# Local attention block: reordered per-tile work on ScalarE, VectorE and TensorE, a double-buffered square buffer, and a new split of probability scaling

A Trainium2 kernel in raw Bass, reviewed for correctness before it was run.

## The reference

~~~python
import numpy as np
import jax
import jax.numpy as jnp
def _softmax(x, axis=-1):
    return jax.nn.softmax(x, axis=axis)
def _gelu(x):
    return jax.nn.gelu(x, approximate=True)
def _silu(x):
    return jax.nn.silu(x)
def _sigmoid(x):
    return jax.nn.sigmoid(x)
def _layernorm(x, axis=-1, eps=1e-05):
    m = jnp.mean(x, axis=axis, keepdims=True)
    v = jnp.var(x, axis=axis, keepdims=True)
    return (x - m) / jnp.sqrt(v + eps)
def _scatter_add(tgt, idx, src, axis=0):
    return tgt.at[idx].add(src)
def _segment_sum(src, seg, n):
    return jax.ops.segment_sum(src, seg, n)
kernel_name = 'mk_prb_d1_jaxref_r8_c470a9'
def setup_inputs(seed: int=0):
    np.random.seed(seed)
    _w = jnp.asarray
    def _L0_attn_setup():
        import jax, jax.numpy as jnp
        import numpy as np
        N_HEADS = 16
        D_MODEL = 128
        D_HEAD = 64
        MAX_SEQ_LEN = 128
        def _pos_bias(rel_pos_bias, T):
            i = jnp.arange(T)[:, None]
            j = jnp.arange(T)[None, :]
            idx = jnp.clip(MAX_SEQ_LEN - 1 - (i - j), 0, MAX_SEQ_LEN - 1)
            bias = rel_pos_bias[:, idx]
            return jnp.where((j <= i)[None], bias, 0.0)
        key = jax.random.key(seed)
        ks = jax.random.split(key, 7)
        std = np.sqrt(2.0 / (D_MODEL + D_HEAD)).astype(np.float32)
        hd = N_HEADS * D_HEAD
        Wq = jax.random.normal(ks[0], (D_MODEL, hd), jnp.float32) * std
        Wk = jax.random.normal(ks[1], (D_MODEL, hd), jnp.float32) * std
        Wv = jax.random.normal(ks[2], (D_MODEL, hd), jnp.float32) * std
        Wo = jax.random.normal(ks[3], (hd, D_MODEL), jnp.float32) * (1.0 / np.sqrt(hd))
        bo = jnp.zeros((D_MODEL,), jnp.float32)
        rel_pos_bias = jax.random.normal(ks[4], (N_HEADS, MAX_SEQ_LEN), jnp.float32) * 0.02
        x = jax.random.normal(ks[5], (4, 128, D_MODEL), jnp.float32)
        return {'x': x, 'Wq': Wq, 'Wk': Wk, 'Wv': Wv, 'Wo': Wo, 'bo': bo, 'rel_pos_bias': rel_pos_bias}
    _L0_attn_in = _L0_attn_setup()
    def _L0_ffn_setup():
        import jax, jax.numpy as jnp
        import numpy as np
        DIM = 128
        DEPTH = 2
        HEADS = 8
        DIM_HEAD = 64
        WINDOW = 64
        INNER = HEADS * DIM_HEAD
        HID = int(DIM * 4 * 2 / 3)
        B, N = (2, 1024)
        QK_SCALE = 8.0
        def shift_token(t):
            t1, t2 = jnp.split(t, 2, axis=-1)
            t2 = jnp.pad(t2, ((0, 0), (1, 0), (0, 0)))[:, :-1]
            return jnp.concatenate([t1, t2], axis=-1)
        def l2norm(t):
            return t / jnp.clip(jnp.linalg.norm(t, axis=-1, keepdims=True), 1e-12)
        def rotate_half(x):
            x1, x2 = jnp.split(x, 2, axis=-1)
            return jnp.concatenate([-x2, x1], axis=-1)
        def rotary_xpos(q, k):
            n = q.shape[-2]
            half_idx = jnp.arange(0, DIM_HEAD, 2, dtype=jnp.float32)
            inv_freq = 1.0 / 10000.0 ** (half_idx / DIM_HEAD)
            t = jnp.arange(n, dtype=jnp.float32)
            freqs = t[:, None] * inv_freq[None, :]
            freqs = jnp.concatenate([freqs, freqs], axis=-1)
            base = (half_idx + 0.4 * DIM_HEAD) / (1.4 * DIM_HEAD)
            power = (t - n // 2) / float(WINDOW // 2)
            scale = base[None, :] ** power[:, None]
            scale = jnp.concatenate([scale, scale], axis=-1)
            cos, sin = (jnp.cos(freqs), jnp.sin(freqs))
            q = q * cos * scale + rotate_half(q) * sin * scale
            k = k * cos / scale + rotate_half(k) * sin / scale
            return (q, k)
        def local_attention(q, k, v):
            b, h, n, d = q.shape
            w = n // WINDOW
            bq = q.reshape(b, h, w, WINDOW, d) * QK_SCALE
            bk = k.reshape(b, h, w, WINDOW, d)
            bv = v.reshape(b, h, w, WINDOW, d)
            def look_around(t):
                p = jnp.pad(t, ((0, 0), (0, 0), (1, 0), (0, 0), (0, 0)))
                return jnp.concatenate([p[:, :, :w], p[:, :, 1:]], axis=3)
            bk, bv = (look_around(bk), look_around(bv))
            bt = jnp.arange(n).reshape(w, WINDOW)
            btp = jnp.pad(bt, ((1, 0), (0, 0)), constant_values=-1)
            btk = jnp.concatenate([btp[:w], btp[1:]], axis=1)
            sim = jnp.einsum('bhwid,bhwjd->bhwij', bq, bk)
            i = bt[:, :, None]
            j = btk[:, None, :]
            mask = (i < j) | (i > j + WINDOW) | (j == -1)
            sim = jnp.where(mask, -jnp.finfo(sim.dtype).max, sim)
            attn = jax.nn.softmax(sim, axis=-1)
            out = jnp.einsum('bhwij,bhwjd->bhwid', attn, bv)
            return out.reshape(b, h, n, d)
        def _layer(x, wqkv, qs, ksc, wo, lg, lb, w1, b1, w2, b2):
            b, n, _ = x.shape
            h = shift_token(x)
            qkv = h @ wqkv
            q, k, v = jnp.split(qkv, 3, axis=-1)
            to_heads = lambda t: t.reshape(b, n, HEADS, DIM_HEAD).transpose(0, 2, 1, 3)
            q, k, v = (to_heads(q), to_heads(k), to_heads(v))
            q = l2norm(q) * qs
            k = l2norm(k) * ksc
            q, k = rotary_xpos(q, k)
            o = local_attention(q, k, v)
            o = o.transpose(0, 2, 1, 3).reshape(b, n, INNER)
            x = x + o @ wo
            h = shift_token(x)
            mu = h.mean(-1, keepdims=True)
            var = h.var(-1, keepdims=True)
            h = (h - mu) / jnp.sqrt(var + 1e-05) * lg + lb
            h = h @ w1 + b1
            a, g = jnp.split(h, 2, axis=-1)
            h = a * jax.nn.gelu(g, approximate=False)
            x = x + h @ w2 + b2
            return x
        key = jax.random.key(seed)
        ks = jax.random.split(key, 6)
        return {'x': jax.random.normal(ks[0], (B, N, DIM), jnp.float32), 'wqkv': jax.random.normal(ks[1], (DEPTH, DIM, 3 * INNER), jnp.float32) * 0.02, 'q_scale': jnp.ones((DEPTH, DIM_HEAD), jnp.float32), 'k_scale': jnp.ones((DEPTH, DIM_HEAD), jnp.float32), 'wo': jax.random.normal(ks[2], (DEPTH, INNER, DIM), jnp.float32) * 0.02, 'ln_g': jnp.ones((DEPTH, DIM), jnp.float32), 'ln_b': jnp.zeros((DEPTH, DIM), jnp.float32), 'w1': jax.random.normal(ks[3], (DEPTH, DIM, 2 * HID), jnp.float32) * 0.02, 'b1': jnp.zeros((DEPTH, 2 * HID), jnp.float32), 'w2': jax.random.normal(ks[4], (DEPTH, HID, DIM), jnp.float32) * 0.02, 'b2': jnp.zeros((DEPTH, DIM), jnp.float32)}
    _L0_ffn_in = _L0_ffn_setup()
    _d = {'L0_attn_x': _L0_attn_in['x'], 'L0_attn_Wq': _L0_attn_in['Wq'], 'L0_attn_Wk': _L0_attn_in['Wk'], 'L0_attn_Wv': _L0_attn_in['Wv'], 'L0_attn_Wo': _L0_attn_in['Wo'], 'L0_attn_bo': _L0_attn_in['bo'], 'L0_attn_rel_pos_bias': _L0_attn_in['rel_pos_bias'], 'L0_ffn_wqkv': _L0_ffn_in['wqkv'], 'L0_ffn_q_scale': _L0_ffn_in['q_scale'], 'L0_ffn_k_scale': _L0_ffn_in['k_scale'], 'L0_ffn_wo': _L0_ffn_in['wo'], 'L0_ffn_ln_g': _L0_ffn_in['ln_g'], 'L0_ffn_ln_b': _L0_ffn_in['ln_b'], 'L0_ffn_w1': _L0_ffn_in['w1'], 'L0_ffn_b1': _L0_ffn_in['b1'], 'L0_ffn_w2': _L0_ffn_in['w2'], 'L0_ffn_b2': _L0_ffn_in['b2']}
    _x0 = _d['L0_attn_x']
    _d['L0_attn_x'] = jax.random.normal(jax.random.fold_in(jax.random.key(seed), 1), (16, 512, 128), dtype=_x0.dtype)
    del _x0
    return _d
def reference(L0_attn_x, L0_attn_Wq, L0_attn_Wk, L0_attn_Wv, L0_attn_Wo, L0_attn_bo, L0_attn_rel_pos_bias, L0_ffn_wqkv, L0_ffn_q_scale, L0_ffn_k_scale, L0_ffn_wo, L0_ffn_ln_g, L0_ffn_ln_b, L0_ffn_w1, L0_ffn_b1, L0_ffn_w2, L0_ffn_b2):
    def _L0_attn_ref(x, Wq, Wk, Wv, Wo, bo, rel_pos_bias):
        import jax, jax.numpy as jnp
        import numpy as np
        N_HEADS = 16
        D_MODEL = 128
        D_HEAD = 64
        MAX_SEQ_LEN = 128
        def _pos_bias(rel_pos_bias, T):
            i = jnp.arange(T)[:, None]
            j = jnp.arange(T)[None, :]
            idx = jnp.clip(MAX_SEQ_LEN - 1 - (i - j), 0, MAX_SEQ_LEN - 1)
            bias = rel_pos_bias[:, idx]
            return jnp.where((j <= i)[None], bias, 0.0)
        B, T, _ = x.shape
        H, dh = (N_HEADS, D_HEAD)
        q = (x @ Wq).reshape(B, T, H, dh).transpose(0, 2, 1, 3)
        k = (x @ Wk).reshape(B, T, H, dh).transpose(0, 2, 1, 3)
        v = (x @ Wv).reshape(B, T, H, dh).transpose(0, 2, 1, 3)
        logits = jnp.einsum('bhqd,bhkd->bhqk', q, k)
        i = jnp.arange(T)[:, None]
        j = jnp.arange(T)[None, :]
        causal = jnp.where(j > i, -jnp.inf, 0.0)
        logits = logits + causal[None, None] + _pos_bias(rel_pos_bias, T)[None]
        logits = logits / dh
        probs = jax.nn.softmax(logits, axis=-1)
        out = jnp.einsum('bhqk,bhkd->bhqd', probs, v)
        out = out.transpose(0, 2, 1, 3).reshape(B, T, H * dh)
        return out @ Wo + bo
    def _L0_ffn_ref(x, wqkv, q_scale, k_scale, wo, ln_g, ln_b, w1, b1, w2, b2):
        import jax, jax.numpy as jnp
        import numpy as np
        DIM = 128
        DEPTH = 2
        HEADS = 8
        DIM_HEAD = 64
        WINDOW = 64
        INNER = HEADS * DIM_HEAD
        HID = int(DIM * 4 * 2 / 3)
        B, N = (2, 1024)
        QK_SCALE = 8.0
        def shift_token(t):
            t1, t2 = jnp.split(t, 2, axis=-1)
            t2 = jnp.pad(t2, ((0, 0), (1, 0), (0, 0)))[:, :-1]
            return jnp.concatenate([t1, t2], axis=-1)
        def l2norm(t):
            return t / jnp.clip(jnp.linalg.norm(t, axis=-1, keepdims=True), 1e-12)
        def rotate_half(x):
            x1, x2 = jnp.split(x, 2, axis=-1)
            return jnp.concatenate([-x2, x1], axis=-1)
        def rotary_xpos(q, k):
            n = q.shape[-2]
            half_idx = jnp.arange(0, DIM_HEAD, 2, dtype=jnp.float32)
            inv_freq = 1.0 / 10000.0 ** (half_idx / DIM_HEAD)
            t = jnp.arange(n, dtype=jnp.float32)
            freqs = t[:, None] * inv_freq[None, :]
            freqs = jnp.concatenate([freqs, freqs], axis=-1)
            base = (half_idx + 0.4 * DIM_HEAD) / (1.4 * DIM_HEAD)
            power = (t - n // 2) / float(WINDOW // 2)
            scale = base[None, :] ** power[:, None]
            scale = jnp.concatenate([scale, scale], axis=-1)
            cos, sin = (jnp.cos(freqs), jnp.sin(freqs))
            q = q * cos * scale + rotate_half(q) * sin * scale
            k = k * cos / scale + rotate_half(k) * sin / scale
            return (q, k)
        def local_attention(q, k, v):
            b, h, n, d = q.shape
            w = n // WINDOW
            bq = q.reshape(b, h, w, WINDOW, d) * QK_SCALE
            bk = k.reshape(b, h, w, WINDOW, d)
            bv = v.reshape(b, h, w, WINDOW, d)
            def look_around(t):
                p = jnp.pad(t, ((0, 0), (0, 0), (1, 0), (0, 0), (0, 0)))
                return jnp.concatenate([p[:, :, :w], p[:, :, 1:]], axis=3)
            bk, bv = (look_around(bk), look_around(bv))
            bt = jnp.arange(n).reshape(w, WINDOW)
            btp = jnp.pad(bt, ((1, 0), (0, 0)), constant_values=-1)
            btk = jnp.concatenate([btp[:w], btp[1:]], axis=1)
            sim = jnp.einsum('bhwid,bhwjd->bhwij', bq, bk)
            i = bt[:, :, None]
            j = btk[:, None, :]
            mask = (i < j) | (i > j + WINDOW) | (j == -1)
            sim = jnp.where(mask, -jnp.finfo(sim.dtype).max, sim)
            attn = jax.nn.softmax(sim, axis=-1)
            out = jnp.einsum('bhwij,bhwjd->bhwid', attn, bv)
            return out.reshape(b, h, n, d)
        def _layer(x, wqkv, qs, ksc, wo, lg, lb, w1, b1, w2, b2):
            b, n, _ = x.shape
            h = shift_token(x)
            qkv = h @ wqkv
            q, k, v = jnp.split(qkv, 3, axis=-1)
            to_heads = lambda t: t.reshape(b, n, HEADS, DIM_HEAD).transpose(0, 2, 1, 3)
            q, k, v = (to_heads(q), to_heads(k), to_heads(v))
            q = l2norm(q) * qs
            k = l2norm(k) * ksc
            q, k = rotary_xpos(q, k)
            o = local_attention(q, k, v)
            o = o.transpose(0, 2, 1, 3).reshape(b, n, INNER)
            x = x + o @ wo
            h = shift_token(x)
            mu = h.mean(-1, keepdims=True)
            var = h.var(-1, keepdims=True)
            h = (h - mu) / jnp.sqrt(var + 1e-05) * lg + lb
            h = h @ w1 + b1
            a, g = jnp.split(h, 2, axis=-1)
            h = a * jax.nn.gelu(g, approximate=False)
            x = x + h @ w2 + b2
            return x
        for l in range(DEPTH):
            x = _layer(x, wqkv[l], q_scale[l], k_scale[l], wo[l], ln_g[l], ln_b[l], w1[l], b1[l], w2[l], b2[l])
        return x
    x = L0_attn_x
    xn = _layernorm(x, axis=-1)
    x = x + _L0_attn_ref(xn, L0_attn_Wq, L0_attn_Wk, L0_attn_Wv, L0_attn_Wo, L0_attn_bo, L0_attn_rel_pos_bias) + _L0_ffn_ref(xn, L0_ffn_wqkv, L0_ffn_q_scale, L0_ffn_k_scale, L0_ffn_wo, L0_ffn_ln_g, L0_ffn_ln_b, L0_ffn_w1, L0_ffn_b1, L0_ffn_w2, L0_ffn_b2)
    return x
_drawn_inputs = setup_inputs
def setup_inputs(seed=0):
    import zlib
    import numpy as np
    out = dict(_drawn_inputs(seed))
    spreads = {'L0_attn_bo': (0.0, 0.8),
     'L0_ffn_q_scale': (1.0, 0.6),
     'L0_ffn_k_scale': (1.0, 0.6),
     'L0_ffn_ln_g': (1.0, 0.6),
     'L0_ffn_ln_b': (0.0, 0.8),
     'L0_ffn_b1': (0.0, 0.8),
     'L0_ffn_b2': (0.0, 0.436)}
    factors = {'L0_attn_Wq': 4.413,
     'L0_attn_Wk': 4.458,
     'L0_attn_rel_pos_bias': 64.0,
     'L0_ffn_wqkv': 3.735,
     'L0_ffn_wo': 3.735,
     'L0_ffn_w1': 6.182,
     'L0_ffn_w2': 6.092}
    for name, (base, spread) in spreads.items():
        noise = np.random.default_rng([zlib.crc32(name.encode()), seed]).standard_normal(out[name].shape)
        drawn = base * np.exp(spread * noise) if base else spread * noise
        out[name] = jnp.asarray(drawn.astype(out[name].dtype))
    for name, factor in factors.items():
        out[name] = (out[name] * factor).astype(out[name].dtype)
    return out
~~~

## The kernel before

This version passed the check below.

Parts that the change does not touch are left out, as marked.

~~~python
import numpy as np
import concourse.bass as bass
from concourse import mybir
from contextlib import ExitStack
F32 = mybir.dt.float32
F32R = mybir.dt.float32r
ALU = mybir.AluOpType
ACT = mybir.ActivationFunctionType
AX = mybir.AxisListType
P = 128
B, T, D = 16, 512, 128
TT = T // P
NT = B * TT
H, DH = 16, 64
HP = H // 2
HD = H * DH
NREL = 128
EXT = 384
NEG = -1.0e30
LN_EPS = 1e-5
FH = 8
FI = FH * DH
FC = FI // P
WIN = 64
KEYS = P + WIN
HID = 341
CH = [128, 128, 85]
DEPTH = 2
LOFF = [0, 128, 384, 768]
LSZ = 1280
POFF = [0, 512, 896, 1152]
RING = 4
LAG = 2
# ... lines 34 to 37 left out
AHEAD = {13: ["XT"], 14: ["V0", "V1"], 15: ["G0", "V2", "V3"]}
START = [n for g in sorted(AHEAD) for n in AHEAD[g]]
# ... lines 40 to 105 left out
def causal_attention(nc, c, x, Wq, Wk, Wv, Wo, bo, rel, out, ext_dram):
    xf, ident, bank = c["xf"], c["ident"], c["bank"]
    with ExitStack() as ctx:
        def sb(name, shape, dt=F32):
            return ctx.enter_context(nc.sbuf_tensor(name, shape, dt))
        def sem(name):
            return ctx.enter_context(nc.semaphore(name))
# ... lines 113 to 127 left out
        L = sb("L", [P, RING, LSZ])
# ... lines 129 to 131 left out
        PT = sb("PT", [P, 2, LSZ])
# ... lines 133 to 313 left out
        def _(dve):
# ... lines 315 to 357 left out
            def slot(b, g, par):
# ... lines 359 to 361 left out
                def logits(i):
# ... lines 363 to 368 left out
                    nc.vector.tensor_tensor_reduce(
                        out=L[:, g % RING, LOFF[i]:LOFF[i] + (i + 1) * P], in0=ps_scores[i % 2][:, 0:(i + 1) * P],
                        in1=bias_tab[:, g, T - (i + 1) * P:T], scale=-1.0 / DH, scalar=3.0e38,
                        op0=ALU.add, op1=ALU.min, accum_out=nmax[:, g % RING, i:i + 1]).then_inc(s_L, 1)
                def probs(j):
                    if tail is None:
                        return
# ... lines 376 to 379 left out
                    nc.vector.tensor_copy(PT[:, h % 2, POFF[j]:POFF[j] + T - j * P],
                                          ps_probsT[j % 2][:, 0:T - j * P]).then_inc(s_TE, 1)
                probs(0)
                logits(0)
                head = lagging(b, g, par, 1)
# ... lines 385 to 393 left out
                logits(1)
                probs(1)
                logits(2)
                for n in items[0:1]:
                    if n[0][0] in "XG":
                        low_part(*n)
                probs(2)
                logits(3)
                probs(3)
                for n in items[1:]:
                    if n[0][0] in "XG":
# ... lines 405 to 416 left out
        def _(pe):
# ... lines 418 to 427 left out
            for k in range(4):
                if k >= 2:
                    pe.wait_ge(s_mlo, k - 1)
                for n in range(4):
                    h = 8 * (k // 2) + 2 * n + k % 2
                    r, o = DH * (h % 2), (h // 2) * P
                    last = nc.tensor.matmul(ps_probsT[k % 2][:, n * P:n * P + P], wqT[r:r + DH, o:o + P],
                                            wkT[r:r + DH, o:o + P], start=True, stop=True)
                last.then_inc(s_m, 1)
            def product(out, a, b, start=True, stop=True):
# ... lines 438 to 469 left out
            def slot(b, g, par):
# ... lines 471 to 482 left out
                def transposes(j):
# ... lines 484 to 492 left out
                    last.then_inc(s_T, 1)
                def values(j, head):
                    if head is None:
                        return
                    hb, h, _ = head
                    r = DH * (h % 2)
                    pe.wait_ge(s_TE, at(hb, 4 * H, 4 * h + j + 1))
                    if j == 0 and h % 2 == 0:
                        pe.wait_ge(s_Ol, at(hb, HP, h // 2))
                    if j == 0 and h % 8 == 0:
                        pe.wait_ge(s_ihi, item_count(hb, "V3" if h == 0 else "V7"))
                    nc.tensor.matmul(ps_heads[r:r + DH, j * P:T], v[:, j, h * DH:h * DH + DH],
                                     PT[:, h % 2, POFF[j]:POFF[j] + T - j * P], start=(j == 0),
                                     stop=(j == TT - 1)).then_inc(s_PV, 1)
# ... lines 507 to 517 left out
                transposes(0)
                values(2, lagging(b, g, par, LAG + 1))
                values(3, lagging(b, g, par, LAG + 1))
                scores(0)
                scores(1)
# ... lines 523 to 525 left out
                scores(2)
                values(0, tail)
                transposes(2)
                y_share()
                values(1, tail)
                scores(3)
                transposes(3)
# ... lines 533 to 576 left out
def load_attention_weights(eng, c, d, l, s):
    def row(a):
        return a[bass.ds(l, 1), :].to_broadcast([P, DH])
    eng.dma_start(c["wqkv"][:], d["wqkv"][bass.ds(l, 1), :, :].squeeze(0)).then_inc(s, 16)
    eng.dma_start(c["wo4"][:], d["wo"][bass.ds(l, 1), :, :].squeeze(0).rearrange("(c p) n -> p c n", p=P)).then_inc(s, 16)
    eng.dma_start(c["qk_scale"][:, 0, :], row(d["q_scale"])).then_inc(s, 16)
    eng.dma_start(c["qk_scale"][:, 1, :], row(d["k_scale"])).then_inc(s, 16)
def local_attention(nc, c, d, l, w):
    xf, ident, bank, hs, sem = c["xf"], c["ident"], c["bank"], c["hs"], w["attn"]
    ps_q, ps_k, ps_v, ps_s, ps_t, ps_o = bank[0], bank[1], bank[2], bank[3:5], bank[5:7], bank[7]
    hT_hi, hT_lo, w_hi, w_lo = w["hT_hi"], w["hT_lo"], w["w_hi"], w["w_lo"]
    sq, ssq, rn, rq8 = w["sq"], w["ssq"], w["rn"], w["rq8"]
    qa, qb, ka, kb = w["qa"], w["qb"], w["ka"], w["kb"]
    qr, kr, qT, kT, v, L, nmax, rsum, rinv, PT, OT = (w[n] for n in (
# ... lines 591 to 600 left out
        tb, tt = tile
        cols = KEYS if tt > 0 else P
        eng.wait_ge(sem["PT_done"], at(tb, 4 * TT, 4 * tt + k + 1))
        eng.wait_ge(sem["pv_done"], at(tb, 4 * TT, 4 * tt + k - 3))
        copy(PT[:, k, :, 0:cols], ps_t[k % 2][:, 0:2 * KEYS].rearrange("p (a k) -> p a k", a=2)[:, :, 0:cols],
             *how).then_inc(sem[f"PT_out{k}"], 1)
    @block.sync
    def _(sp):
        def slot(b, t):
            if not (isinstance(b, int) and b == 0):
                sp.wait_ge(sem["hT_done"], at(b, TT, t - TT + 1))
            load_shifted(sp, hs, xf, b, t, sem[f"hs{t}"])
        tile_slots(sp, slot, lag=0)
        s = sem["weights"]
        sp.dma_start(c["w1"][:], d["w1"][bass.ds(l, 1), :, :].squeeze(0)).then_inc(s, 16)
        sp.dma_start(c["w2"][:, 0:2, :], d["w2"][bass.ds(l, 1), 0:2 * P, :].squeeze(0).rearrange("(c p) n -> p c n", p=P)).then_inc(s, 16)
        sp.dma_start(c["w2"][0:CH[2], 2, :], d["w2"][bass.ds(l, 1), 2 * P:HID, :].squeeze(0)).then_inc(s, 16)
        sp.dma_start(c["w2"][CH[2]:CH[2] + 1, 2, :], d["b2"][bass.ds(l, 1), :]).then_inc(s, 16)
        with nc.allow_non_contiguous_dma(reason="a few columns, once a layer"):
            sp.dma_start(c["ln"][:, 0:1], d["ln_g"][bass.ds(l, 1), :].rearrange("l p -> p l")).then_inc(s, 16)
            sp.dma_start(c["ln"][:, 1:2], d["ln_b"][bass.ds(l, 1), :].rearrange("l p -> p l")).then_inc(s, 16)
            for part in range(2):
                for j in range(3):
                    o = part * HID + j * P
                    sp.dma_start(c["b1"][0:CH[j], part * 3 + j:part * 3 + j + 1],
                                 d["b1"][bass.ds(l, 1), o:o + CH[j]].rearrange("l p -> p l")).then_inc(s, 16)
        sp.wait_ge(s, 16 * 12)
    ACT_HEADS = 6
    @block.gpsimd
    def _(pool):
        for n in w["mlp"].values():
            pool.sem_clear(n)
        for k in range(4):
            nc.gpsimd.tensor_tensor(tab[:, :, k, :], w["rope"][:, :, k, :],
                                    c["qk_scale"][:, k // 2, :].unsqueeze(1).to_broadcast([P, TT, DH]),
                                    ALU.mult).then_inc(sem["tab"], 1)
        def halves(a, r):
            return a.rearrange("p (h r e) -> p h r e", h=FH, r=2)[:, :, r, :]
        def slot(b, t):
            two, four = tile_back(b, t, 2), tile_back(b, t, 4)
            if four is not None:
                tb, tt = four
                lo = first_key(tt)
                n = FH - ACT_HEADS
                pool.wait_ge(sem["rinv"], at(tb, TT, tt + 1))
                o = WIN + ACT_HEADS * KEYS
                a = L[:, tt % 2, o:o + n * KEYS].rearrange("p (h k) -> p h k", h=n)[:, :, lo:KEYS]
                nc.gpsimd.tensor_tensor(a, a, rinv[:, tt % 2, ACT_HEADS:FH].unsqueeze(2).to_broadcast([P, n, KEYS - lo]),
                                        ALU.mult).then_inc(sem["probs_pool"], 1)
            if two is not None:
                tb, tt = two
                r = tt % 2
                pool.wait_ge(sem["qab"], at(tb, TT, tt + 1))
                pool.wait_ge(sem["qT_done"], at(tb, TT, tt))
                for s in range(2):
                    nc.gpsimd.tensor_tensor(halves(qr[:], s), halves(qa[:, r, :], s), halves(qb[:, r, :], 1 - s),
                                            ALU.add).then_inc(sem["qr"], 1)
                pool.wait_ge(sem["kab"], at(tb, TT, tt + 1))
                pool.wait_ge(sem["kT_done"], at(tb, TT, tt))
                for s in range(2):
                    nc.gpsimd.tensor_tensor(halves(kr[:], s), halves(ka[:, r, :], s), halves(kb[:, r, :], 1 - s),
                                            ALU.add).then_inc(sem["k_rotated"], 1)
                pool.wait_ge(sem["ssq"], at(tb, TT, tt + 1))
                nc.gpsimd.tensor_tensor(rn[:, r, :], ssq[:, r, :], w["mhalf"][:], ALU.pow).then_inc(sem["rn"], 1)
                pool.wait_ge(sem["rn"], at(tb, TT, tt + 1))
                pool.wait_ge(sem["k_rotated"], at(tb, 2 * TT, 2 * tt + 2))
                kr3 = kr[:].rearrange("p (h e) -> p h e", h=FH)
                nc.gpsimd.tensor_tensor(kr3, kr3, rn[:, r, FH:2 * FH].unsqueeze(2).to_broadcast([P, FH, DH]),
                                        ALU.mult).then_inc(sem["kr"], 1)
                pool.wait_ge(sem["logits"], at(tb, 8 * TT, 8 * (tt - 1)))
                pool.sem_inc(w["gate_pool"], 1)
                nc.gpsimd.tensor_scalar(rq8[:, r, :], rn[:, r, 0:FH], -8.0, 1.0, ALU.mult, ALU.mult).then_inc(sem["rq8"], 1)
        tile_slots(pool, slot)
    @block.scalar
    def _(act):
        def slot(b, t):
            now, one, two, three, four, five = (tile_back(b, t, k) for k in range(6))
            if five is not None:
                xb, xt = five
                act.wait_ge(sem["pv_done"], at(xb, 4 * TT, 4 * xt + 4))
                act.wait_ge(sem["wo_done"], at(xb, TT, xt))
                nc.scalar.activation(OT[:], ps_o[:].rearrange("p (c q) -> p c q", c=FC), ACT.Copy).then_inc(sem["OT_out"], 1)
            if three is not None:
                ob, ot = three
                act.wait_ge(sem["qT_done"], at(ob, TT, ot + 1))
                act.wait_ge(sem["scores"], at(ob, 8 * TT, 8 * ot))
                nc.scalar.activation(qT[:], ps_t[0][:], ACT.Copy).then_inc(sem["qT_out"], 1)
                act.wait_ge(sem["kT_done"], at(ob, TT, ot + 1))
                nc.scalar.activation(kT[:, :, ot * P:ot * P + P], ps_t[1][:].rearrange("p (c k) -> p c k", c=FC),
                                     ACT.Copy).then_inc(sem["kT_out"], 1)
            def probs(h):
                if four is None:
                    return
                tb, tt = four
                act.wait_ge(sem["rinv"], at(tb, TT, tt + 1))
                a = Lh(tt % 2, h, first_key(tt), KEYS)
                nc.scalar.activation(a, a, ACT.Copy, scale=rinv[:, tt % 2, h:h + 1]).then_inc(sem["probs_act"], 1)
            def exps(h):
                if three is None:
                    return
                act.wait_ge(sem["logits"], at(ob, 8 * TT, 8 * ot + h + 1))
                a = Lh(ot % 2, h, first_key(ot), KEYS)
                nc.scalar.activation(a, a, ACT.Exp, bias=nmax[:, ot % 2, h:h + 1], scale=-1.0,
                                     accum_out=rsum[:, ot % 2, h:h + 1]).then_inc(sem["exp"], 1)
            def square(k):
                if one is None:
                    return
                ib, it = one
                act.wait_ge(sem["qk_done"], at(ib, 2 * TT, 2 * it + k + 1))
                act.wait_ge(sem["ssq"], at(ib, TT, it))
                nc.scalar.activation(sq[:, k, :], (ps_q, ps_k)[k][:], ACT.Square).then_inc(sem["sq"], 1)
            probs(0)
            probs(1)
            square(0)
            exps(0)
            probs(2)
            probs(3)
            square(1)
            exps(1)
            if two is not None:
                vb, vt = two
                act.wait_ge(sem["v_done"], at(vb, TT, vt + 1))
                act.wait_ge(sem["pv_done"], at(vb, 4 * TT, 4 * (vt - 2)))
                nc.scalar.activation(v[:, vt, :], ps_v[:], ACT.Copy).then_inc(sem["v_out"], 1)
            exps(2)
            probs(4)
            probs(5)
            exps(3)
            if four is not None:
                evacuate_PT(act, nc.scalar.activation, four, 1, (ACT.Copy,))
            exps(4)
            exps(5)
            exps(6)
            exps(7)
            if now is not None:
                act.wait_ge(sem["hT_done"], at(b, TT, t + 1))
                nc.scalar.activation(hT_hi[:, t % 2, :], ps_t[0][:, 0:P], ACT.Copy).then_inc(sem["hT_hi"], 1)
        tile_slots(act, slot)
    @block.vector
    def _(dve):
        def gate():
            dve.sem_inc(w["gate_dve"], 1)
        nc.vector.tensor_copy(w_hi[:], c["wqkv"][:]).then_inc(sem["w_hi"], 1)
        dve.wait_ge(sem["w_hi"], 1)
        nc.vector.tensor_tensor(w_lo[:], c["wqkv"][:], w_hi[:].bitcast(F32), ALU.subtract).then_inc(sem["w_lo"], 1)
        dve.wait_ge(sem["tab"], 4)
        def slot(b, t):
            now, one, two, three, four, five = (tile_back(b, t, k) for k in range(6))
            def logits(h):
                if three is None:
                    return
                ob, ot = three
                lo = first_key(ot)
                dve.wait_ge(sem["scores"], at(ob, 8 * TT, 8 * ot + h + 1))
                if h == 0:
                    dve.wait_ge(sem["PT_done"], at(ob, 4 * TT, 4 * (ot - 1)))
                    dve.wait_ge(sem["rq8"], at(ob, TT, ot + 1))
                gate()
                nc.vector.tensor_tensor_reduce(out=Lh(ot % 2, h, lo, KEYS), in0=ps_s[h % 2][:, lo:KEYS], in1=mask[:, lo:KEYS],
                                               scale=rq8[:, ot % 2, h:h + 1], scalar=3.0e38, op0=ALU.add, op1=ALU.min,
                                               accum_out=nmax[:, ot % 2, h:h + 1]).then_inc(sem["logits"], 1)
            def table_product(k):
                if one is None:
                    return
                ib, it = one
                src, dst = (ps_q, ps_k)[k // 2], (qa, qb, ka, kb)[k]
                if k % 2 == 0:
                    dve.wait_ge(sem["sq"], at(ib, 2 * TT, 2 * it + 1 + k // 2))
                    dve.wait_ge(sem[("qr", "k_rotated")[k // 2]], at(ib, 2 * TT, 2 * (it - 1)))
                ins = nc.vector.tensor_tensor(dst[:, it % 2, :].rearrange("p (h e) -> p h e", h=FH),
                                              src[:].rearrange("p (h e) -> p h e", h=FH),
                                              tab[:, it, k, :].unsqueeze(1).to_broadcast([P, FH, DH]), ALU.mult)
                if k % 2 == 1:
                    ins.then_inc(sem[("qab", "kab")[k // 2]], 1)
            def sums():
                if one is None:
                    return
                ib, it = one
                dve.wait_ge(sem["sq"], at(ib, 2 * TT, 2 * it + 2))
                nc.vector.tensor_reduce(w["ssum"][:], sq[:].rearrange("p k (h e) -> p (k h) e", e=DH), AX.X,
                                        ALU.add).then_inc(sem["ssum"], 1)
                dve.wait_ge(sem["ssum"], at(ib, TT, it + 1))
                dve.wait_ge(sem["rn"], at(ib, TT, it - 1))
                nc.vector.tensor_scalar(ssq[:, it % 2, :], w["ssum"][:], 1.0e-24, None, ALU.max).then_inc(sem["ssq"], 1)
            def probsT(k):
                if four is not None:
                    evacuate_PT(dve, nc.vector.tensor_copy, four, k)
            if four is not None:
                tb, tt = four
                dve.wait_ge(sem["exp"], at(tb, 8 * TT, 8 * tt + 8))
                nc.vector.reciprocal(rinv[:, tt % 2, :], rsum[:, tt % 2, :]).then_inc(sem["rinv"], 1)
            table_product(0)
            logits(0)
            logits(1)
            table_product(1)
            if five is not None:
                xb, xt = five
                dve.wait_ge(sem["wo_done"], at(xb, TT, xt + 1))
                a = xf[:, bass.ds(xb * TT + xt, 1), :].squeeze(1)
                nc.vector.tensor_tensor(a, ps_o[:, 0:D], a, ALU.add).then_inc(sem["x_out"], 1)
            probsT(0)
            logits(2)
            logits(3)
            table_product(2)
            logits(4)
            logits(5)
            probsT(2)
            table_product(3)
            logits(6)
            logits(7)
            probsT(3)
            sums()
            if now is not None:
                dve.wait_ge(sem["hT_hi"], at(b, TT, t + 1))
                nc.vector.tensor_tensor(hT_lo[:, t % 2, :], ps_t[0][:, 0:P], hT_hi[:, t % 2, :].bitcast(F32),
                                        ALU.subtract).then_inc(sem["hT_lo"], 1)
        tile_slots(dve, slot)
    @block.tensor
    def _(pe):
        pe.wait_ge(sem["w_lo"], 1)
        def slot(b, t):
            now, one, two, three, four, five = (tile_back(b, t, k) for k in range(6))
            def project(k, ps):
                ib, it = one
                col = slice(k * FI, k * FI + FI)
                nc.tensor.matmul(ps[:], hT_hi[:, it % 2, :], w_hi[:, col], start=True, stop=False)
                nc.tensor.matmul(ps[:], hT_lo[:, it % 2, :], w_hi[:, col], start=False, stop=False)
                return nc.tensor.matmul(ps[:], hT_hi[:, it % 2, :], w_lo[:, col], start=False, stop=True)
            def scores(h):
                if three is None:
                    return
                ob, ot = three
                k, r = h // 2, DH * (h % 2)
                if h == 0:
                    pe.wait_ge(sem["qT_out"], at(ob, TT, ot + 1))
                    pe.wait_ge(sem["kT_out"], at(ob, TT, ot + 1))
                pe.wait_ge(sem["logits"], at(ob, 8 * TT, 8 * ot + h - 1))
                lo = first_key(ot)
                nc.tensor.matmul(ps_s[h % 2][:, lo:KEYS], qT[r:r + DH, k, :],
                                 kT[r:r + DH, k, ot * P - WIN + lo:ot * P + P], start=True, stop=True).then_inc(sem["scores"], 1)
            def transposes(k):
                if four is None:
                    return
                tb, tt = four
                if 2 * k < ACT_HEADS:
                    pe.wait_ge(sem["probs_act"], at(tb, ACT_HEADS * TT, ACT_HEADS * tt + 2 * k + 2))
                else:
                    pe.wait_ge(sem["probs_pool"], at(tb, TT, tt + 1))
# ... lines 849 to 852 left out
                elif five is not None:
                    pe.wait_ge(sem[f"PT_out{k + 2}"], at(five[0], TT, five[1] + 1))
                ps = ps_t[k % 2]
                for a in range(2):
                    h = 2 * k + a
                    last = nc.tensor.transpose(ps[:, a * KEYS:a * KEYS + P], Lh(tt % 2, h, WIN, KEYS), ident[:])
                    if tt > 0:
                        last = nc.tensor.transpose(ps[:, a * KEYS + P:a * KEYS + KEYS], Lh(tt % 2, h, -WIN, WIN)[0:WIN],
                                                   ident[0:WIN, 0:WIN])
                last.then_inc(sem["PT_done"], 1)
            def values(k):
                if four is None:
                    return
                tb, tt = four
                if k == 0:
                    pe.wait_ge(sem["v_out"], at(tb, TT, tt + 1))
                    if five is not None:
                        pe.wait_ge(sem["x_out"], at(five[0], TT, five[1] + 1))
                pe.wait_ge(sem[f"PT_out{k}"], at(tb, TT, tt + 1))
                for a in range(2):
                    h, r = 2 * k + a, DH * a
                    last = nc.tensor.matmul(ps_o[r:r + DH, k * P:k * P + P], v[:, tt, h * DH:h * DH + DH],
                                            PT[:, k, a, 0:P], start=True, stop=(tt == 0))
                    if tt > 0:
                        last = nc.tensor.matmul(ps_o[r:r + DH, k * P:k * P + WIN], v[WIN:P, tt - 1, h * DH:h * DH + DH],
                                                PT[WIN:P, k, a, P:KEYS], start=False, stop=True)
                last.then_inc(sem["pv_done"], 1)
            if three is not None:
                ob, ot = three
                if one is not None:
                    pe.wait_ge(sem["hT_lo"], at(one[0], TT, one[1] + 1))
                elif five is not None:
                    pe.wait_ge(sem["PT_out2"], at(five[0], TT, five[1] + 1))
                pe.wait_ge(sem["qr"], at(ob, 2 * TT, 2 * ot + 2))
                for k in range(FC):
                    last = nc.tensor.transpose(ps_t[0][:, k * P:k * P + P], qr[:, k * P:k * P + P], ident[:])
                last.then_inc(sem["qT_done"], 1)
                if five is not None:
                    pe.wait_ge(sem["PT_out3"], at(five[0], TT, five[1] + 1))
                pe.wait_ge(sem["kr"], at(ob, TT, ot + 1))
                for k in range(FC):
                    last = nc.tensor.transpose(ps_t[1][:, k * P:k * P + P], kr[:, k * P:k * P + P], ident[:])
                last.then_inc(sem["kT_done"], 1)
            if one is not None:
                ib, it = one
                pe.wait_ge(sem["hT_lo"], at(ib, TT, it + 1))
                pe.wait_ge(sem["qab"], at(ib, TT, it))
                project(0, ps_q).then_inc(sem["qk_done"], 1)
                pe.wait_ge(sem["kab"], at(ib, TT, it))
                project(1, ps_k).then_inc(sem["qk_done"], 1)
            scores(0)
            scores(1)
            if five is not None:
                xb, xt = five
                pe.wait_ge(sem["OT_out"], at(xb, TT, xt + 1))
                for k in range(FC):
                    last = nc.tensor.matmul(ps_o[:, 0:D], OT[:, k, :], c["wo4"][:, k, :], start=(k == 0), stop=(k == FC - 1))
                last.then_inc(sem["wo_done"], 1)
            transposes(0)
            scores(2)
            scores(3)
            transposes(1)
            values(0)
            scores(4)
            scores(5)
            transposes(2)
            values(1)
            scores(6)
            scores(7)
            transposes(3)
            values(2)
            if now is not None:
                pe.wait_ge(sem[f"hs{t}"], at(b, shifted_count(t), shifted_count(t)))
                if three is not None:
                    pe.wait_ge(sem["qT_out"], at(three[0], TT, three[1] + 1))
                if four is not None:
                    pe.wait_ge(sem["PT_out2"], at(four[0], TT, four[1] + 1))
                nc.tensor.transpose(ps_t[0][:, 0:P], hs[:, t, :], ident[:]).then_inc(sem["hT_done"], 1)
            if one is not None:
                pe.wait_ge(sem["v_out"], at(ib, TT, it))
                project(2, ps_v).then_inc(sem["v_done"], 1)
            values(3)
        tile_slots(pe, slot)
    block_ctx.__exit__(None, None, None)
def gated_mlp(nc, c, d, l, w):
    xf, ident, bank, hs, sem = c["xf"], c["ident"], c["bank"], c["hs"], w["mlp"]
    ps_g, ps_a, ps_t, ps_y = bank[0:3], bank[3:6], bank[6], bank[7]
    stats, mv, ve, rstd, hn, hT, G, Hh = (w[n] for n in ("stats", "mv", "ve", "rstd", "hn", "mT", "G", "Hh"))
    block_ctx = nc.Block()
    block = block_ctx.__enter__()
    @block.sync
    def _(sp):
        load_attention_weights(sp, c, d, 1 - l, sem["weights"])
        def slot(b):
            for t in range(TT):
                if not (isinstance(b, int) and b == 0):
                    sp.wait_ge(sem["hn"], at(b, TT, t - TT + 1))
                load_shifted(sp, hs, xf, b, t, sem[f"hs{t}"])
        slot(0)
        with sp.Fori(1, B) as b:
            slot(b)
        sp.wait_ge(sem["weights"], 64)
    @block.gpsimd
    def _(pool):
        for n in w["attn"].values():
            pool.sem_clear(n)
        with pool.Fori(0, B) as b:
# ... lines 960 to 962 left out
    def _(act):
        def slot(b):
            now, one = batch_back(b, 0), batch_back(b, 1)
            if one is not None:
                for j in range(3):
                    act.wait_ge(sem["ga_done"], at(one, 6, 2 * j + 1))
                    n = CH[j]
                    nc.scalar.activation(G[0:n, j, :], ps_g[j][0:n, :], ACT.Gelu, bias=c["b1"][0:n, 3 + j:4 + j]).then_inc(sem["gelu"], 1)
# ... lines 971 to 975 left out
    def _(dve):
        def gate():
            dve.sem_inc(w["gate_dve"], 1)
        def slot(b):
            now, one, two = (batch_back(b, k) for k in range(3))
            if now is not None:
                for t in range(TT):
# ... lines 983 to 989 left out
                nc.vector.tensor_scalar(ve[:], mv[:, :, 1], LN_EPS, None, ALU.add).then_inc(sem["ve"], 1)
            if two is not None:
                dve.wait_ge(sem["y_done"], at(two, 1, 1))
                a = xf[:, bass.ds(two * TT, TT), :]
                nc.vector.tensor_tensor(a, ps_y[:].rearrange("p (t d) -> p t d", d=D), a, ALU.add).then_inc(sem["x_out"], 1)
            if one is not None:
                for j in range(3):
                    n = CH[j]
                    dve.wait_ge(sem["gelu"], at(one, 3, j + 1))
                    dve.wait_ge(sem["ga_done"], at(one, 6, 2 * j + 2))
                    nc.vector.scalar_tensor_tensor(out=Hh[0:n, j, :], in0=ps_a[j][0:n, :], scalar=c["b1"][0:n, j:j + 1],
                                                   in1=G[0:n, j, :], op0=ALU.add, op1=ALU.mult).then_inc(sem["H"], 1)
# ... lines 1002 to 1009 left out
    def _(pe):
        def slot(b):
            now, one, two = (batch_back(b, k) for k in range(3))
            if two is not None:
                pe.wait_ge(sem["H"], at(two, 3, 3))
                if not (isinstance(two, int) and two == 0):
                    pe.wait_ge(sem["x_out"], at(two, 1, 0))
                for t in range(TT):
                    for j in range(3):
# ... lines 1019 to 1021 left out
                last.then_inc(sem["y_done"], 1)
            if one is not None:
                pe.wait_ge(sem["hT_out"], at(one, 1, 1))
                for j in range(3):
                    n = CH[j]
# ... lines 1027 to 1033 left out
                last.then_inc(sem["T_done"], 1)
        batch_slots(pe, slot, 2)
    block_ctx.__exit__(None, None, None)
ATTN_SEMS = ["hs0", "hs1", "hs2", "hs3", "weights", "tab", "w_hi", "w_lo", "hT_done", "hT_hi", "hT_lo", "qk_done", "v_done",
             "v_out", "sq", "ssum", "ssq", "rn", "rq8", "qab", "qr", "kab", "k_rotated", "kr", "qT_done", "qT_out", "kT_done",
             "kT_out", "scores", "logits", "exp", "rinv", "probs_act", "probs_pool", "PT_done", "PT_out0", "PT_out1", "PT_out2",
             "PT_out3", "pv_done", "OT_out", "wo_done", "x_out"]
MLP_SEMS = ["hs0", "hs1", "hs2", "hs3", "weights", "stats", "mv", "ve", "rstd", "hn", "T_done", "hT_out", "ga_done", "gelu", "H",
            "y_done", "x_out"]
def transformer(nc, c, d):
    with ExitStack() as ctx:
        w = {}
        def sb(name, shape, dt=F32):
            w[name] = ctx.enter_context(nc.sbuf_tensor("f_" + name, shape, dt))
            return w[name]
        c["hs"] = sb("hs", [P, TT, D])
        c["wqkv"] = sb("wqkv", [P, 3 * FI])
        c["wo4"] = sb("wo4", [P, FC, D])
        c["qk_scale"] = sb("qk_scale", [P, 2, DH])
        c["w1"] = sb("w1", [P, 2 * HID])
        c["w2"] = sb("w2", [P, 3, D])
        c["b1"] = sb("b1", [P, 6])
        c["ln"] = sb("ln", [P, 2])
        acc = sb("acc", [P, NT, D])
        sb("rope", [P, TT, 4, DH]), sb("tab", [P, TT, 4, DH]), sb("mask", [P, KEYS]), sb("mhalf", [P, 2 * FH])
        sb("w_hi", [P, 3 * FI], F32R), sb("w_lo", [P, 3 * FI], F32R)
        sb("hT_hi", [P, 2, P], F32R), sb("hT_lo", [P, 2, P], F32R)
        sb("sq", [P, 2, FI]), sb("ssum", [P, 2 * FH]), sb("ssq", [P, 2, 2 * FH])
        sb("rn", [P, 2, 2 * FH]), sb("rq8", [P, 2, FH])
        for n in ("qa", "qb", "ka", "kb"):
            sb(n, [P, 2, FI])
        sb("qr", [P, FI]), sb("kr", [P, FI])
        sb("qT", [P, FC, P]), sb("kT", [P, FC, T]), sb("v", [P, TT, FI])
        sb("L", [P, 2, WIN + FH * KEYS]), sb("nmax", [P, 2, FH]), sb("rsum", [P, 2, FH]), sb("rinv", [P, 2, FH])
        sb("PT", [P, FC, 2, KEYS]), sb("OT", [P, FC, P])
        sb("stats", [P, TT, 6]), sb("mv", [P, TT, 2]), sb("ve", [P, TT]), sb("rstd", [P, TT])
        sb("hn", [P, TT, D]), sb("mT", [P, T]), sb("G", [P, 3, T]), sb("Hh", [P, 3, T])
        w["attn"] = {n: ctx.enter_context(nc.semaphore("attn_" + n)) for n in ATTN_SEMS}
        w["mlp"] = {n: ctx.enter_context(nc.semaphore("mlp_" + n)) for n in MLP_SEMS}
        w["gate_dve"] = ctx.enter_context(nc.semaphore("gate2_dve"))
        w["gate_pool"] = ctx.enter_context(nc.semaphore("gate2_pool"))
        s_acc = ctx.enter_context(nc.semaphore("out_read_back"))
        s_load = ctx.enter_context(nc.semaphore("layer0_loaded"))
        s_prep = ctx.enter_context(nc.semaphore("tables_set"))
        s_sum = ctx.enter_context(nc.semaphore("summed"))
        s_st = ctx.enter_context(nc.semaphore("stored"))
        with nc.Block() as block:
            @block.sync
            def _(sp):
                sp.dma_start(w["rope"][:], d["rope"].rearrange("(t p) k e -> p t k e", p=P)).then_inc(s_load, 16)
                load_attention_weights(sp, c, d, 0, s_load)
                sp.dma_start(acc[:], d["out"].rearrange("b (t p) d -> p (b t) d", p=P)).then_inc(s_acc, 16)
                sp.wait_ge(s_load, 80)
            @block.gpsimd
            def _(pool):
# ... lines 1089 to 1117 left out
def rope_constants():
    f = np.float32
    half = np.arange(0, DH, 2, dtype=f)
    inv_freq = f(1.0) / np.power(f(10000.0), half / f(DH))
    t = np.arange(T, dtype=f)
    ang = t[:, None] * inv_freq[None, :].astype(f)
    base = (half + f(0.4 * DH)) / f(1.4 * DH)
    power = (t - T // 2) / f(WIN // 2)
    scale = np.power(base[None, :], power[:, None])
# ... lines 1127 to 1130 left out
def program(nc, x, Wq, Wk, Wv, Wo, bo, rel, wqkv, q_scale, k_scale, wo, ln_g, ln_b, w1, b1, w2, b2, rope, out, ext_dram):
    with ExitStack() as ctx:
        c = {"xf": ctx.enter_context(nc.sbuf_tensor("xf", [P, NT, D], F32)),
             "ident": ctx.enter_context(nc.sbuf_tensor("ident", [P, P], F32)),
             "bank": [ctx.enter_context(nc.psum_tensor(f"bank{i}", [P, 512], F32)) for i in range(8)]}
# ... lines 1136 to 1139 left out
_INS = ["L0_attn_x", "L0_attn_Wq", "L0_attn_Wk", "L0_attn_Wv", "L0_attn_Wo", "L0_attn_bo", "L0_attn_rel_pos_bias",
        "L0_ffn_wqkv", "L0_ffn_q_scale", "L0_ffn_k_scale", "L0_ffn_wo", "L0_ffn_ln_g", "L0_ffn_ln_b", "L0_ffn_w1",
        "L0_ffn_b1", "L0_ffn_w2", "L0_ffn_b2"]
def kernel(**inputs):
# ... lines 1144 to 1149 left out
    for name in _INS:
        a = _np.ascontiguousarray(inputs[name])
        arrays[f"in_{name}"] = a
        args.append(nc.dram_tensor(f"in_{name}", a.shape, _mybir.dt.from_np(a.dtype), kind="ExternalInput").ap())
    rope = rope_constants()
    arrays["rope"] = rope
    args.append(nc.dram_tensor("rope", rope.shape, _mybir.dt.float32, kind="ExternalInput").ap())
    args.append(nc.dram_tensor("out_0", (16, 512, 128), _mybir.dt.float32, kind="ExternalOutput").ap())
    args.append(nc.dram_tensor("bias_rows", (16, 128, 384), _mybir.dt.float32, kind="Internal").ap())
# ... lines 1159 to 1162 left out
~~~

## The change

The change shortens the critical path of each tile slot in the windowed attention. The query projection and its square move to the front of the slot. The next tile's transpose and its high/low split are issued before the last probability transpose. The row sums of squares move one slot later, which `sq` allows by gaining a second buffer. Two more heads of probability scaling go from ScalarE to GpSimd through `ACT_HEADS = 4`.

~~~diff
--- before.py
+++ after.py
@@ -624,9 +624,9 @@
                     o = part * HID + j * P
                     sp.dma_start(c["b1"][0:CH[j], part * 3 + j:part * 3 + j + 1],
                                  d["b1"][bass.ds(l, 1), o:o + CH[j]].rearrange("l p -> p l")).then_inc(s, 16)
         sp.wait_ge(s, 16 * 12)
-    ACT_HEADS = 6
+    ACT_HEADS = 4
     @block.gpsimd
     def _(pool):
         for n in w["mlp"].values():
             pool.sem_clear(n)
@@ -674,13 +674,21 @@
     @block.scalar
     def _(act):
         def slot(b, t):
             now, one, two, three, four, five = (tile_back(b, t, k) for k in range(6))
+            def square(k):
+                if one is None:
+                    return
+                ib, it = one
+                act.wait_ge(sem["qk_done"], at(ib, 2 * TT, 2 * it + k + 1))
+                act.wait_ge(sem["ssq"], at(ib, TT, it - 1))
+                nc.scalar.activation(sq[:, it % 2, k, :], (ps_q, ps_k)[k][:], ACT.Square).then_inc(sem["sq"], 1)
             if five is not None:
                 xb, xt = five
                 act.wait_ge(sem["pv_done"], at(xb, 4 * TT, 4 * xt + 4))
                 act.wait_ge(sem["wo_done"], at(xb, TT, xt))
                 nc.scalar.activation(OT[:], ps_o[:].rearrange("p (c q) -> p c q", c=FC), ACT.Copy).then_inc(sem["OT_out"], 1)
+            square(0)
             if three is not None:
                 ob, ot = three
                 act.wait_ge(sem["qT_done"], at(ob, TT, ot + 1))
                 act.wait_ge(sem["scores"], at(ob, 8 * TT, 8 * ot))
@@ -701,41 +709,31 @@
                 act.wait_ge(sem["logits"], at(ob, 8 * TT, 8 * ot + h + 1))
                 a = Lh(ot % 2, h, first_key(ot), KEYS)
                 nc.scalar.activation(a, a, ACT.Exp, bias=nmax[:, ot % 2, h:h + 1], scale=-1.0,
                                      accum_out=rsum[:, ot % 2, h:h + 1]).then_inc(sem["exp"], 1)
-            def square(k):
-                if one is None:
-                    return
-                ib, it = one
-                act.wait_ge(sem["qk_done"], at(ib, 2 * TT, 2 * it + k + 1))
-                act.wait_ge(sem["ssq"], at(ib, TT, it))
-                nc.scalar.activation(sq[:, k, :], (ps_q, ps_k)[k][:], ACT.Square).then_inc(sem["sq"], 1)
             probs(0)
             probs(1)
-            square(0)
+            square(1)
             exps(0)
             probs(2)
             probs(3)
-            square(1)
             exps(1)
             if two is not None:
                 vb, vt = two
                 act.wait_ge(sem["v_done"], at(vb, TT, vt + 1))
                 act.wait_ge(sem["pv_done"], at(vb, 4 * TT, 4 * (vt - 2)))
                 nc.scalar.activation(v[:, vt, :], ps_v[:], ACT.Copy).then_inc(sem["v_out"], 1)
             exps(2)
-            probs(4)
-            probs(5)
             exps(3)
             if four is not None:
                 evacuate_PT(act, nc.scalar.activation, four, 1, (ACT.Copy,))
             exps(4)
             exps(5)
             exps(6)
-            exps(7)
             if now is not None:
                 act.wait_ge(sem["hT_done"], at(b, TT, t + 1))
                 nc.scalar.activation(hT_hi[:, t % 2, :], ps_t[0][:, 0:P], ACT.Copy).then_inc(sem["hT_hi"], 1)
+            exps(7)
         tile_slots(act, slot)
     @block.vector
     def _(dve):
         def gate():
@@ -772,13 +770,13 @@
                                               tab[:, it, k, :].unsqueeze(1).to_broadcast([P, FH, DH]), ALU.mult)
                 if k % 2 == 1:
                     ins.then_inc(sem[("qab", "kab")[k // 2]], 1)
             def sums():
-                if one is None:
+                if two is None:
                     return
-                ib, it = one
+                ib, it = two
                 dve.wait_ge(sem["sq"], at(ib, 2 * TT, 2 * it + 2))
-                nc.vector.tensor_reduce(w["ssum"][:], sq[:].rearrange("p k (h e) -> p (k h) e", e=DH), AX.X,
+                nc.vector.tensor_reduce(w["ssum"][:], sq[:, it % 2].rearrange("p k (h e) -> p (k h) e", e=DH), AX.X,
                                         ALU.add).then_inc(sem["ssum"], 1)
                 dve.wait_ge(sem["ssum"], at(ib, TT, it + 1))
                 dve.wait_ge(sem["rn"], at(ib, TT, it - 1))
                 nc.vector.tensor_scalar(ssq[:, it % 2, :], w["ssum"][:], 1.0e-24, None, ALU.max).then_inc(sem["ssq"], 1)
@@ -788,12 +786,13 @@
             if four is not None:
                 tb, tt = four
                 dve.wait_ge(sem["exp"], at(tb, 8 * TT, 8 * tt + 8))
                 nc.vector.reciprocal(rinv[:, tt % 2, :], rsum[:, tt % 2, :]).then_inc(sem["rinv"], 1)
+            sums()
             table_product(0)
+            table_product(1)
             logits(0)
             logits(1)
-            table_product(1)
             if five is not None:
                 xb, xt = five
                 dve.wait_ge(sem["wo_done"], at(xb, TT, xt + 1))
                 a = xf[:, bass.ds(xb * TT + xt, 1), :].squeeze(1)
@@ -807,14 +806,13 @@
             probsT(2)
             table_product(3)
             logits(6)
             logits(7)
-            probsT(3)
-            sums()
             if now is not None:
                 dve.wait_ge(sem["hT_hi"], at(b, TT, t + 1))
                 nc.vector.tensor_tensor(hT_lo[:, t % 2, :], ps_t[0][:, 0:P], hT_hi[:, t % 2, :].bitcast(F32),
                                         ALU.subtract).then_inc(sem["hT_lo"], 1)
+            probsT(3)
         tile_slots(dve, slot)
     @block.tensor
     def _(pe):
         pe.wait_ge(sem["w_lo"], 1)
@@ -876,8 +874,13 @@
                     if tt > 0:
                         last = nc.tensor.matmul(ps_o[r:r + DH, k * P:k * P + WIN], v[WIN:P, tt - 1, h * DH:h * DH + DH],
                                                 PT[WIN:P, k, a, P:KEYS], start=False, stop=True)
                 last.then_inc(sem["pv_done"], 1)
+            if one is not None:
+                ib, it = one
+                pe.wait_ge(sem["hT_lo"], at(ib, TT, it + 1))
+                pe.wait_ge(sem["qab"], at(ib, TT, it))
+                project(0, ps_q).then_inc(sem["qk_done"], 1)
             if three is not None:
                 ob, ot = three
                 if one is not None:
                     pe.wait_ge(sem["hT_lo"], at(one[0], TT, one[1] + 1))
@@ -893,12 +896,8 @@
                 for k in range(FC):
                     last = nc.tensor.transpose(ps_t[1][:, k * P:k * P + P], kr[:, k * P:k * P + P], ident[:])
                 last.then_inc(sem["kT_done"], 1)
             if one is not None:
-                ib, it = one
-                pe.wait_ge(sem["hT_lo"], at(ib, TT, it + 1))
-                pe.wait_ge(sem["qab"], at(ib, TT, it))
-                project(0, ps_q).then_inc(sem["qk_done"], 1)
                 pe.wait_ge(sem["kab"], at(ib, TT, it))
                 project(1, ps_k).then_inc(sem["qk_done"], 1)
             scores(0)
             scores(1)
@@ -918,17 +917,17 @@
             transposes(2)
             values(1)
             scores(6)
             scores(7)
-            transposes(3)
-            values(2)
             if now is not None:
                 pe.wait_ge(sem[f"hs{t}"], at(b, shifted_count(t), shifted_count(t)))
                 if three is not None:
                     pe.wait_ge(sem["qT_out"], at(three[0], TT, three[1] + 1))
                 if four is not None:
                     pe.wait_ge(sem["PT_out2"], at(four[0], TT, four[1] + 1))
                 nc.tensor.transpose(ps_t[0][:, 0:P], hs[:, t, :], ident[:]).then_inc(sem["hT_done"], 1)
+            transposes(3)
+            values(2)
             if one is not None:
                 pe.wait_ge(sem["v_out"], at(ib, TT, it))
                 project(2, ps_v).then_inc(sem["v_done"], 1)
             values(3)
@@ -1057,9 +1056,9 @@
         acc = sb("acc", [P, NT, D])
         sb("rope", [P, TT, 4, DH]), sb("tab", [P, TT, 4, DH]), sb("mask", [P, KEYS]), sb("mhalf", [P, 2 * FH])
         sb("w_hi", [P, 3 * FI], F32R), sb("w_lo", [P, 3 * FI], F32R)
         sb("hT_hi", [P, 2, P], F32R), sb("hT_lo", [P, 2, P], F32R)
-        sb("sq", [P, 2, FI]), sb("ssum", [P, 2 * FH]), sb("ssq", [P, 2, 2 * FH])
+        sb("sq", [P, 2, 2, FI]), sb("ssum", [P, 2 * FH]), sb("ssq", [P, 2, 2 * FH])
         sb("rn", [P, 2, 2 * FH]), sb("rq8", [P, 2, FH])
         for n in ("qa", "qb", "ka", "kb"):
             sb(n, [P, 2, FI])
         sb("qr", [P, FI]), sb("kr", [P, FI])
~~~

## The check

The check is the build for the chip, then a run in the instruction-level simulator with its race detector on. The run must end, and the outputs must be finite and agree with the reference within bounds. The ways it can end:

A. it passes
B. a data race: two accesses to the same memory (SBUF, PSUM or DRAM) that nothing orders, a PSUM bank conflict among them
C. a semaphore race: a wait that different increments can meet, or an increment or clear that is not ordered with a wait and can change what the wait sees
D. deadlock or hang: instructions wait on each other for ever, whether the build finds the cycle, the simulator stops, or the run times out
E. NaN or inf turns up in an output or on the way
F. wrong values: finite, but they differ from the reference by more than the check allows
G. a read of memory that was never written or still holds another tile's data, or an access out of bounds
H. the build refuses the kernel: no space, an operand or instruction that the hardware rules do not allow, or a check of the builder such as low-precision accumulation
I. the chip stops the program with an error

## The review, before the run

Below, n is the slot number; `one` is tile n-1, `two` is n-2, and so on.

**Deadlock.** The cross-engine order within slot n was walked.
- TensorE `project(0)` needs `hT_lo` of n-1 and `qab` of n-2, both from VectorE slot n-1.
- `square(0)` then needs only that projection, plus `ssq` from slot n-1.
- `sums()` for n-2 needs the squares from ScalarE slot n-1 and an older `rn`.
- `table_product(0)` and `(1)` need `square(0)`. `logits(0)` needs scores, which need `qT_out`/`kT_out`; on ScalarE these come after `square(0)`.
- The `now` transpose needs `PT_out2`. VectorE issues that before `logits(6)`, after `transposes(2)`.
- `hT_hi` follows `exps(6)`, whose score is issued before the `now` transpose.
- `probsT(3)` follows `hT_lo`, and `transposes(3)` follows the `now` transpose.
- `values(3)` comes last and waits for `PT_out3`.

Every edge points to earlier work, so no cycle was found. The first slots use subsets of these edges, and the drain puts waits on `PT_out2`/`PT_out3` of `five`, also earlier work, in place of some.

**PSUM `ps_t[0]`.** The order is q transpose, T0, T2, hT.
- T0 follows `scores(0)`, which waited for `qT_out`.
- hT waits `PT_out2` of `four`.
- The next q transpose waits `hT_lo` of `one`, or `PT_out2` of `five` in the drain.

**PSUM `ps_t[1]`.** `probsT(3)` is now the last VectorE work of a slot, but the k transpose waits `PT_out3` of `five` explicitly. T3 writes this other bank while `hT_hi`/`hT_lo` read `ps_t[0]`.

**`ps_q`, `ps_k`.** `project` waits `qab`/`kab` of the previous tile. Those products waited for the square, so both readers are done.

**`sq`.** Tile `it` overwrites the half of tile it-2. ScalarE waits `ssq >= it - 1`, so tiles 0 to it-2 are reduced. At tile 0 `it - 1` is -1, like the existing `rn` wait. TT is 4, so parity survives batch edges.

**`ssq`.** It is written in slot n after `rn >= it - 1`, so GpSimd has read tile it-2. `rn`, `kr` and `rq8` come later in that GpSimd slot, and the users of `kr` and `rq8` are in slot n+1.

**`ssum`, the place that deserves the least trust.** It has one buffer. Previously `square` waited `ssq >= it`, so the reduce of tile `it` was ordered behind the `tensor_scalar` of tile it-1 through ScalarE. That wait is now one tile looser. From tile 2 on, the scores/logits handshake still orders the two.

Between tiles 0 and 1 no logits run. The second reduce waits `sq >= 4`, which does not depend on `ssq` reaching 1. What remains is a read followed by a later write on the same in-order VectorE, with four table products and `hT_lo` between. The Trainium skill's VectorE page warns about a same-engine read after a write, and that case keeps its `ssum` wait. A write after a read in one FIFO should not overtake. A detector that demands a semaphore even there would report a race.

**`ACT_HEADS = 4`.** GpSimd takes heads 4 to 7: `o = WIN + 4*KEYS`, four heads, `rinv[..., 4:8]`. T0 and T1 wait `probs_act` for 4*tt+2 and 4*tt+4; T2 and T3 wait `probs_pool`. Head 4's `Lh(tt % 2, h, -WIN, WIN)` reads the tail of head 3, which ScalarE scales. TensorE already waited for all four ScalarE heads in T1, so this is ordered.

**`exps(7)` after `hT_hi`.** `rinv` still waits for all eight exps.

**`hT_hi`/`hT_lo` reuse.** `hT_done` of n comes after `project(2)` of n-2 in slot n-1.

**`qa` to `kb`.** The waits on `qr` and `k_rotated` are unchanged. `qab` on the second product covers the first on an in-order engine.

**Space and shapes.** `sq` adds 4 KiB. The listed tensors plus `xf` and `ident` come to about 185 KiB per partition, under the roughly 208 KiB usable. `sq[:, it % 2]` gives [P, 2, 512], and (k h) merges with stride 64.

**Numerics.** The arithmetic is unchanged; only the engine scaling heads 4 and 5 differs.

Chances: A 66%, B 19%, C 2%, D 5%, E 1%, F 3%, G 1%, H 2%, I 1%.

Forecast: A

## The result

The version failed with a data race.

~~~text
RaceCondition: Single-core race (core 0)
WRITE(f_ssum) without proper synchronization with prior op READ(f_ssum) which is DVE instruction #3969, but this WRITE is only synchronized with DVE instructions through #3968.
Prior Instruction I-9230 : DVE TensorScalarPtr wait:S[attn_rn]>=0 out=[dt.float32@f_ssq_set:[[32, 128], [1, 16]]] in=[dt.float32@f_ssum_set:[[16, 128], [1, 16]], 0.000000000000000000000001] op0=AluOpType.max reverse0=False op1=AluOpType.bypass reverse1=False apply_transpose=False is_tensor_scalar_addr=False is_scalar_tensor_tensor=False is_tensor_tensor_scan=False negate_second_output=False  update:S[attn_ssq]++1
Current Instruction I-9242 : DVE TensorReduce wait:S[attn_sq]>=4 out=[dt.float32@f_ssum_set:[[16, 128], [1, 16]]] in=[dt.float32@f_sq_set+1024:[[2048, 128], [64, 16], [1, 64]]] op=AluOpType.add axis=AxisListType.X  update:S[attn_ssum]++1
~~~

## The repair

A later version passed the same check. Against the failing version:

~~~diff
--- before.py
+++ after.py
@@ -769,18 +769,19 @@
                                               src[:].rearrange("p (h e) -> p h e", h=FH),
                                               tab[:, it, k, :].unsqueeze(1).to_broadcast([P, FH, DH]), ALU.mult)
                 if k % 2 == 1:
                     ins.then_inc(sem[("qab", "kab")[k // 2]], 1)
             def sums():
                 if two is None:
                     return
                 ib, it = two
                 dve.wait_ge(sem["sq"], at(ib, 2 * TT, 2 * it + 2))
+                dve.wait_ge(sem["ssq"], at(ib, TT, it))
                 nc.vector.tensor_reduce(w["ssum"][:], sq[:, it % 2].rearrange("p k (h e) -> p (k h) e", e=DH), AX.X,
                                         ALU.add).then_inc(sem["ssum"], 1)
                 dve.wait_ge(sem["ssum"], at(ib, TT, it + 1))
                 dve.wait_ge(sem["rn"], at(ib, TT, it - 1))
                 nc.vector.tensor_scalar(ssq[:, it % 2, :], w["ssum"][:], 1.0e-24, None, ALU.max).then_inc(sem["ssq"], 1)
             def probsT(k):
                 if four is not None:
                     evacuate_PT(dve, nc.vector.tensor_copy, four, k)
             if four is not None:
~~~

## Why

**The fault.** `ssum` has one buffer, and VectorE both writes and reads it. In `sums()` the `tensor_reduce` writes `w["ssum"][:]`, and the `tensor_scalar` reads it into `ssq`. The next tile's reduce overwrites the same bytes, so it must be ordered after the previous tile's `tensor_scalar`.

Before the change that order came from ScalarE. `square` for tile `it` waited `act.wait_ge(sem["ssq"], at(ib, TT, it))`, which the `tensor_scalar` of tile it-1 satisfies. The reduce of tile `it` waits for both squares through `sq`. A chain was: `tensor_scalar` of it-1, `ssq`, square of it, `sq`, reduce of it.

The change gives `sq` two halves and loosens the wait to `at(ib, TT, it - 1)`. That is right for `sq`. The old wait also ordered `ssum`, and `ssum` still has one buffer.

**The tool's message, counted out.** The writer waits `S[attn_sq]>=4`. With ib = 0 and threshold 2*it + 2, this is it = 1. The read at `f_sq_set+1024`, the second half of `sq`, agrees. The reader writes `f_ssq_set` with no offset, so its tile is even, and it is tile 0. Its printed `S[attn_rn]>=0`, where `it - 1` is -1, suggests clamping; the definition of `at` is left out.

Both squares of tile 1 ask no more of `ssq` than `>= 0`, and their `qk_done` waits do not depend on it, so `sq` can reach 4 without `ssq` reaching 1.

With slots numbered from 0, the reader is in slot 2 and the writer opens the VectorE work of slot 3. Between them VectorE issues the four table products of tile 1 and `hT_lo` of tile 2. Their waits are on `sq`, on `qr` and `k_rotated` at 0, and on `hT_hi`. None of these depends on the `tensor_scalar` of tile 0 having finished. The write is therefore synchronised "only ... through #3968", one short of the read at #3969. The detector gave the program order of these two VectorE instructions no credit.

From tile 2 on, the slot that ran the previous tile's `sums()` also contains logits. `logits(2)` waits for `scores(2)`, which waited for `logits(0)`, issued after that slot's `sums()`. By the code this supplies the missing order. No run shows it separately.

**The repair.** One line is added before the reduce: `dve.wait_ge(sem["ssq"], at(ib, TT, it))`. For tile 1 it waits for `ssq >= 1`, which the completion of tile 0's `tensor_scalar` raises. It restores directly on VectorE the edge that used to run through ScalarE. For tile 0 of batch 0 the threshold is 0. For every later tile the increment comes from an earlier instruction on the same engine, so the wait cannot close a cycle.

This is a real ordering edge, not a way round the detector: completion of the read now precedes the write.

Everything else in the change stays in the version that passed. That covers `ACT_HEADS = 4`, the doubled `sq`, the early `project(0)` and `square(0)`, the moved transposes, the moved `exps(7)` and `probsT(3)`, and the later `sums()`. None of these needed undoing. A second `ssum` buffer would be another route; it is not run.

**Not settled.** The message does not name the layer. No printed output shows whether the values would have been wrong without the wait.

## On a chip

Harm looks unlikely, but nothing shown measures it. The Trainium skill's page "VectorE: DVE Perf Modes" measures a stale same-engine read after a write, removed by one intervening Vector instruction; it gives no measurement for a write after a read. Here, by the code, five Vector instructions on a strict FIFO stand between the read and the overwrite, so the objection shown is the checker's.

## The review in hindsight

The review found the buffer, the cause and the exact pair. It said that the ScalarE wait "is now one tile looser", that "Between tiles 0 and 1 no logits run", and that `sq >= 4` "does not depend on `ssq` reaching 1". The tool reported this pair, yet the review gave B 19% and forecast A.

The step that went wrong is letting "A write after a read in one FIFO should not overtake" settle the forecast. That is an argument about hardware, and the check is a race detector. The review wrote that a detector demanding a semaphore there "would report a race" but did not decide whether this one does.

The code gave hints. VectorE already waits on its own increments, with `dve.wait_ge(sem["ssum"], at(ib, TT, it + 1))` and `dve.wait_ge(sem["w_hi"], 1)`, and engines here are stated to need same-engine waits often. Those are reads after writes, so they do not prove the rule for the reverse order. The earlier version's pass offered no comfort either, because there a semaphore chain covered every tile's reuse of `ssum`. With no chain left for one pair and no code line closing the doubt, B was the better call.

Its other findings, such as `ACT_HEADS = 4`, the PSUM banks and the absence of a cycle, agree with the later version that passed.

## What to carry to other kernels

When a buffer is doubled and its wait loosened by one trip, list every other buffer that the old wait ordered through the same chain, and check each of them, first those that still have one copy. Check the first trips on their own, because handshakes that supply an order in steady state may not have started. For this race detector, program order on VectorE did not order a write after a read: between the two there must be a wait on a completed semaphore increment or an explicit drain.
